# A change to a kernel

A Trainium2 kernel in raw Bass. Each change is traced through the code before it is run; then its result is given, and at the end why.

## The inputs

From the reference program:

~~~python
kernel_name = 'mk_vit_tower_postln_d1_tok_img1024_r4_8a078d'
~~~

The reference program's inputs, by name, type and shape:

~~~text
x: float32 [16, 3, 96, 96]
L0_tok_W: float32 [768, 256]
L0_attn_ln1_g: float32 [256]
L0_attn_ln1_b: float32 [256]
L0_attn_Wqkv: float32 [256, 768]
L0_attn_bqkv: float32 [768]
L0_attn_Wo: float32 [256, 256]
L0_attn_bo: float32 [256]
L0_attn_ln2_g: float32 [256]
L0_attn_ln2_b: float32 [256]
L0_attn_W1: float32 [256, 1024]
L0_attn_b1: float32 [1024]
L0_attn_W2: float32 [1024, 256]
L0_attn_b2: float32 [256]
L0_ffn_W1: float32 [8, 256, 1024]
L0_ffn_b1: float32 [8, 1024]
L0_ffn_W2: float32 [8, 1024, 256]
L0_ffn_b2: float32 [8, 256]
L0_ffn_Wr: float32 [256, 8]
L0_ffn_br: float32 [8]
~~~

## The kernel

This version passes the check below. Parts that the changes do not touch are left out, as marked.

~~~python
from contextlib import ExitStack
import numpy as np
import concourse.bass as bass
from concourse.bass import ds
from concourse import mybir
ALU = mybir.AluOpType
ACT = mybir.ActivationFunctionType
F32 = mybir.dt.float32
BF16 = mybir.dt.bfloat16
I32 = mybir.dt.int32
AX = mybir.AxisListType.X
P = 128
IMGS, SEQ, D, H, HD = 16, 36, 256, 16, 16
TOK = IMGS * SEQ
KT = D // P
TILES = [(t, min(P, TOK - t)) for t in range(0, TOK, P)]
NT = len(TILES)
PATCH_K = 3 * 16 * 16 // P
F = 1024
# ... lines 20 to 30 stand in the diff
HALF = 64
PER = 2
CAP = PER * SL
GP = P // SL
FG = F // GP
FIXED = E * PER
SPARE = max(k + (TOK - k * CAP - k) // SL for k in range(1, E + 1) if TOK >= k * (CAP + 1))
RF = FIXED // GP
RD = -(-SPARE // GP)
NR = RF + RD
# ... lines 41 to 44 left out
EXP_W = KT * F + FT * D
ROW_W = D + 2
EPS = 1e-5
NEG = -1e30
# ... lines 49 to 55 stand in the diff
        at += w
    return out, at
def shape_constants():
    lay, width = const_layout()
    c = np.zeros((P, width), np.float32)
    p = np.arange(P)
    def put(name, a):
        lo, hi = lay[name]
        c[:, lo:hi] = np.broadcast_to(a, (P,) + a.shape[1:]).reshape(P, hi - lo)
    put("ident", np.eye(P))
    put("headmask", ((p[:, None] % 64) // HD == np.arange(4)[None, :]).astype(np.float32))
    inv = 1.0 / 10000.0 ** (np.arange(0, HD, 2, dtype=np.float32) / np.float32(HD))
    pos = ((p[:, None] + P * np.arange(NT)[None, :]) % SEQ).astype(np.float32)
    ang = pos[:, :, None] * np.concatenate([inv, inv]).astype(np.float32)[None, None, :]
    sign = np.where(np.arange(HD) < HD // 2, -1.0, 1.0)
    put("cos", np.cos(ang))
    put("sin", np.sin(ang) * sign)
    put("before", (p[:, None] < p[None, :]).astype(np.float32))
    put("ones", np.ones((P, P)))
    vm = (p[:, None] // SEQ == np.arange(H)[None, :] % HG).astype(np.float32)
    put("vmask", np.repeat(vm, HD, axis=1))
    q = p % 64
# ... lines 78 to 83 stand in the diff
    put("spareno", np.repeat(np.arange(GP * RD), E)[None, :])
    put("slotno", np.arange(P)[None, :])
    put("tokid", np.stack([np.broadcast_to(p[:, None] + 1, (P, NT)), np.broadcast_to(P * np.arange(NT), (P, NT))], 2))
    put("eidx", np.arange(E)[None, :])
    put("home", CAP * np.arange(E)[None, :])
    put("away", RF * P - CAP - CAP * np.arange(E)[None, :])
    put("roundno", GP * np.arange(RD)[None, :])
    put("owner", (np.arange(FIXED) // PER)[None, :])
    put("part", np.where((p // SL != 1) & (p % SL < E), p % SL, -1)[:, None])
    return c
def tower(nc, xT_d, tokw_d, wqkv_d, wo_d, w1_d, w2_d, we_d, wr_d, rows_d, cols_d, eb_d, const_d, out_d):
    ctx = ExitStack()
    with ctx:
        def sb(name, shape, dt=F32):
            return ctx.enter_context(nc.sbuf_tensor(name, shape, dt))
        def sem(name):
            return ctx.enter_context(nc.semaphore(name))
        lay, cw = const_layout()
        const = sb("const", [P, cw])
        def cst(name):
            return const[:, lay[name][0]:lay[name][1]]
        ident = cst("ident")
        tok_dram = nc.dram_tensor("token_rows", [TOK + 1, ROW_W], F32, kind="Internal").ap()
        v_dram = nc.dram_tensor("v_scratch", [TOK, D], F32, kind="Internal").ap()
# ... lines 108 to 110 left out
        at = [0]
        def carve(n):
            at[0] += n
            assert at[0] <= (E - RES) * EXP_W
# ... lines 115 to 124 stand in the diff
        km = km_f.rearrange("p (t h n) -> p t h n", t=KT, h=4)
        xT = km_f[:, 0:PATCH_K * TOK].rearrange("p (k n) -> p k n", k=PATCH_K)
        wo = sb("wo", [P, KT, D])
        w1 = carve(KT * F).rearrange("p (k n) -> p k n", k=KT)
# ... lines 129 to 135 left out
        mid = sb("mid", [P, NT, D])
        pay = sb("pay", [P, NT, ROW_W])
        x2 = carve(NT * D).rearrange("p (i c) -> p i c", i=NT)
        nT = sb("nT", [P, KT, TOK])
        oT = nT
# ... lines 141 to 143 left out
        scr = sb("scr", [P, 6336 + 576 + 16])
        nrm = [x2, pay, pay]
        qk = scr[:, 0:1024].rearrange("p (b n) -> p b n", b=2)
        ropec = scr[:, 1024:2048].rearrange("p (b n) -> p b n", b=2)
# ... lines 148 to 156 stand in the diff
        ehT = scr[:, 2816:2816 + 2 * GP * FG].rearrange("p (b s n) -> p b s n", b=2, s=GP)
        xr = scr[:, 4864:4864 + NR * ROW_W].rearrange("p (r c) -> p r c", r=NR)
        perm = scr[:, 0:NT * P].rearrange("p (i n) -> p i n", i=NT)
        AW = NT * P // 2
        spots = [scr[:, NT * P + b * AW:NT * P + (b + 1) * AW] for b in range(2)]
# ... lines 162 to 177 left out
        tmp = sb("tmp", [P, GP * RD * E])
        table = sb("table", [P, 1])
        meta = sb("meta", [P, GP * RD])
        metai = sb("metai", [P, GP * RD + 1], I32)
# ... lines 182 to 184 left out
        more = sb("more", [P, RD + 1])
        row = sb("row", [P, NT])
        pos = sb("pos", [P, NT])
# ... lines 188 to 196 stand in the diff
        bank += [bank45[:, 0:512], bank45[:, 512:1024]]
        bank67 = ctx.enter_context(nc.psum_tensor("bank67", [P, 1024], F32))
        bank += [bank67[:, 0:512], bank67[:, 512:1024]]
        xt_in = [sem(f"xt_in{k}") for k in range(PATCH_K)]
        const_in = sem("const_in")
        rows_in = sem("rows_in")
# ... lines 203 to 209 stand in the diff
        half_ready = sem("half_ready")
        dve = sem("dve")
        pl = sem("pl")
        nrm_ready = [sem(f"nrm_ready{l}") for l in range(3)]
        nT_mm = [sem(f"nT_mm{l}") for l in range(3)]
        nT_ready = [sem(f"nT_ready{l}") for l in range(3)]
# ... lines 216 to 219 left out
        ropes_ready = sem("ropes_ready")
        rope_ready = sem("rope_ready")
        vt_ready = sem("vt_ready")
# ... lines 223 to 229 stand in the diff
        dif_ready = sem("dif_ready")
        prob_ready = sem("prob_ready")
# ... lines 232 to 237 stand in the diff
        x2_ready = sem("x2_ready")
        hx_ready = sem("hx_ready")
        up_mm = sem("up_mm")
# ... lines 241 to 297 left out
        def w1_of(e, g, k):
            at = e * EXP_W + (g * KT + k) * FG
            return we[:, at:at + FG]
        def w2_of(e, j):
            at = e * EXP_W + KT * F + j * D
# ... lines 303 to 307 left out
        def spare_w1_of(i, g, k):
            at = (g * KT + k) * FG
# ... lines 310 to 316 left out
        def _(sp):
# ... lines 318 to 322 left out
            sp.dma_start(rows[:, :], rows_d.broadcast_to((P, 5 * D + NT * E))).then_inc(rows_in, 16)
            sp.dma_start(wqkv[:, :, :], wqkv_d).then_inc(wqkv_in, 16)
            sp.dma_start(wo[:, :, :], wo_d).then_inc(mlp_in, 16)
            sp.dma_start(w1[:, :, :], w1_d).then_inc(mlp_in, 16)
            sp.dma_start(w2[:, :, :], w2_d).then_inc(mlp_in, 16)
            sp.dma_start(wr[:, :, :], wr_d).then_inc(mlp_in, 16)
            sp.wait_ge(blank_ready, 1)
            sp.dma_start(tok_dram[0:1, :], blank[:, :]).then_inc(rows_out, 16)
# ... lines 331 to 349 stand in the diff
            sp.wait_ge(hx_ready, NT)
            for e in range(E - 1, E):
                sp.dma_start(we[:, e * EXP_W:(e + 1) * EXP_W], we_d[e]).then_inc(we_in[e], 16)
            whole = TOK // P
# ... lines 354 to 356 left out
            sp.dma_start(tok_dram[1 + whole * P:, :], pay[0:TOK - whole * P, whole, :]).then_inc(rows_out, 16)
            def owner(k):
                return sp.value_load(metai[0:1, k:k + 1], min_val=0, max_val=E - 1)
            def spare_up(k, e):
                i, lo = k % (2 * GP), 0
                for dst in spare_homes[i]:
                    n = dst.shape[-1]
                    sp.dma_start(dst, we_d[ds(e, 1), :, lo:lo + n].rearrange("o p c -> (o p) c"))\
                        .then_inc(spare_w1[i], 16)
                    lo += n
            def spare_down(k, e):
                at = k % (2 * GP) * EXP_W + KT * F
# ... lines 369 to 413 left out
        def _(pe):
            def transpose_tile(l, i):
                t0, n = TILES[i]
                b = bank[(1 if l == 2 else 5) + i % 2]
                pe.wait_ge(nrm_ready[l], i + 1)
                if i >= 2:
                    pe.wait_ge(nT_ready[l], i - 1)
# ... lines 421 to 423 left out
            def embed(i, k):
                t0, n = TILES[i]
                at = 0 if i < NT - 1 else HALF * (k % 2)
# ... lines 427 to 438 left out
            for i in range(NT):
# ... lines 440 to 442 left out
                for k in range(PATCH_K // 3, PATCH_K):
                    if i == 0:
                        pe.wait_ge(xt_in[k], 32)
# ... lines 446 to 459 stand in the diff
                last.then_inc(qk_mm, 1)
            def project_v(i):
                t0, n = TILES[i]
                dst = bank[6 if i == NT - 1 else 2 * (i % 2) + 1]
                for k in range(KT):
                    last = pe.matmul(dst[0:n, 0:D], nT[:, k, t0:t0 + n], wqkv[:, k, 2 * D:3 * D],
                                     start=(k == 0), stop=(k == KT - 1))
                last.then_inc(v_mm, 1)
            def turn_qk(i):
                t0, n = TILES[i]
# ... lines 470 to 472 left out
                else:
                    pe.wait_ge(qT_ready, i)
                    pe.wait_ge(km_ready, i)
                for j, dst in enumerate((bank[4][:, 0:P], bank[4][:, P:2 * P], bank[7][:, 0:P], bank[4][:, 2 * P:3 * P])):
                    last = pe.transpose(dst[:, 0:n], ropec[0:n, i % 2, j * P:(j + 1) * P], ident[0:n, 0:n])
# ... lines 478 to 580 stand in the diff
                pe.wait_ge(nT_ready[1], -(-h1 // P))
                for j in range(FT):
                    q = s * FT + j
                    if q < 4:
                        pe.wait_ge(x2_ready, q + 1)
                    if FT - 1 - LATE <= q < FT - 1:
                        transpose_tile(1, NT - FT + 1 + q)
# ... lines 588 to 594 stand in the diff
                pe.wait_ge(hid_ready, FT if t0 + n <= PARTS[0][1] else 2 * FT)
                if i == 0:
                    pe.wait_ge(x2_ready, NT)
                if i == 1:
                    pe.wait_ge(nT_ready[1], NT)
                if i == NT - 1:
                    pe.wait_ge(rows_in, 16)
                    pe.matmul(bank[3][:, 0:NT * E], cst("ones")[0:1, :], rows[0:1, 5 * D:],
                              start=True, stop=False, skip_group_check=True)
                for j in range(FT):
                    at = 0 if i < NT - 1 else HALF * (j % 2)
                    step = 1 if i < NT - 1 else 2
                    last = pe.matmul(bank[(4 + i) % 8][at:at + n, 0:D], hidT[:, j, t0:t0 + n], w2[:, j, :],
                                     start=(j < step), stop=(j >= FT - step))
                last.then_inc(down_mm, 1)
            def logits(i):
                t0, n = TILES[i]
                pe.wait_ge(nT_ready[2], i + 1)
# ... lines 613 to 649 left out
            def number(q):
                pe.wait_ge(permb_ready, q + 1)
                dst = bank[5 if q < RF else 7][:, 2 * P + q:2 * P + q + 1]
# ... lines 653 to 748 left out
        def _(v):
            count = [0]
            def link(ins):
                count[0] += 1
                ins.then_inc(dve, 1)
                v.wait_ge(dve, count[0])
            def mark(ins):
# ... lines 756 to 763 left out
            def normalise(l, src, lo, hi):
# ... lines 765 to 767 left out
                for i in range(lo, hi):
                    n = TILES[i][1]
                    v.tensor_scalar(nrm[l][0:n, i, 0:D], src[0:n, i, :], mv[0:n, i, 0:1], nw[0:n, 1, i:i + 1],
                                    ALU.subtract, ALU.mult).then_inc(nrm_ready[l], 1)
            def empty_qk(i):
# ... lines 773 to 778 left out
                v.tensor_tensor(qk[0:n, i % 2, :], bank[2 * (i % 2)][0:n, :], rows[0:n, 0:2 * D],
                                ALU.add).then_inc(qk_ready, 1)
            def empty_v(i):
                n = TILES[i][1]
                src = bank[6 if i == NT - 1 else 2 * (i % 2) + 1]
                v.wait_ge(v_mm, i + 1)
                v.tensor_tensor(vt[0:n, i, :], src[0:n, 0:D], rows[0:n, 2 * D:3 * D],
                                ALU.add).then_inc(vt_ready, 1)
            def rotate(i):
# ... lines 788 to 792 left out
                s4 = ropes[0:n, i % 2, :].rearrange("p (h a c) -> p h a c", a=2, c=HD // 2)
# ... lines 794 to 798 left out
            def mask_keys(i):
                t0, n = TILES[i]
                v.wait_ge(qkT_mm, i + 1)
                src = bank[7][:, 0:n].rearrange("p (o n) -> p o n", o=1).broadcast_to((P, 4, n))
                hm = cst("headmask").rearrange("p (h o) -> p h o", o=1).broadcast_to((P, 4, n))
                v.tensor_tensor(km[:, 0, :, t0:t0 + n], src, hm, ALU.mult).then_inc(km_ready, 1)
            link(v.memset(mv[:, :, :], 1.0))
            link(v.memset(onehotb[:, :, :], 0.0))
            for lo, hi in ((0, 1), (1, 3), (3, NT)):
                for i in range(lo, hi):
                    if i == NT - 1:
                        n = TILES[i][1]
                        v.wait_ge(half_ready, 1)
                        v.tensor_tensor(res[0:n, i, :], bank[i][0:n, 0:D], res[0:n, i, :], ALU.add).then_inc(res_ready, 1)
                    v.wait_ge(res_ready, i + 1)
                    stats(res, i)
# ... lines 815 to 860 stand in the diff
                add_x2(i)
            normalise(1, x2, 2, NT)
            v.wait_ge(bias_in, 16 * 3)
            link(v.tensor_copy(biasb[:, :], bias[:, :]))
            for lo in (2 * SL, 3 * SL):
                link(v.tensor_tensor(bias[lo:, :], bias[lo:, :], biasb[lo:, :], ALU.subtract))
                link(v.tensor_copy(biasb[lo:, :], bias[lo:, :]))
            v.sem_inc(bias_split, 3)
            for lo, hi in ((0, 2), *((i, i + 1) for i in range(2, NT))):
                for i in range(lo, hi):
# ... lines 871 to 873 left out
                    link(v.tensor_tensor(mid[0:n, i, :], bank[(4 + i) % 8][0:n, 0:D], res[0:n, i, :], ALU.add))
# ... lines 875 to 879 left out
            v.tensor_copy(pay[:, :, D + 1], cst("tokno")).then_inc(pay_ready, 1)
# ... lines 881 to 885 left out
            top = lmax[:, :].rearrange("p (i o) -> p i o", o=1).broadcast_to(lgb)
            link(v.tensor_tensor(first[:, :, :], lgp, top, ALU.is_equal))
            v.tensor_tensor(lg[:, :, :], lgp, top, ALU.subtract).then_inc(shift_ready, 1)
# ... lines 889 to 899 left out
            v.reciprocal(pay[:, :, D], gate[:, :]).then_inc(pay_ready, 1)
# ... lines 901 to 913 left out
            def ask(q, where):
                if q >= len(permb):
                    v.wait_ge(tid_mm, q - len(permb) + 1)
                v.scalar_tensor_tensor(out=permb[q % len(permb)],
# ... lines 918 to 920 left out
                                       op0=ALU.add, op1=ALU.is_equal).then_inc(permb_ready, 1)
            def told(lo, hi):
                v.wait_ge(tid_mm, hi)
                v.tensor_copy(tidi[:, lo:hi], bank[5 if lo < RF else 7][:, 2 * P + lo:2 * P + hi]).then_inc(tid_ready, 1)
# ... lines 925 to 930 left out
            link(v.tensor_tensor(tb, counts.broadcast_to((P, E, GP * RD)), cst("thr").rearrange("p (e j) -> p e j", e=E),
                                 ALU.is_gt))
# ... lines 933 to 953 left out
            v.tensor_scalar(metai[:, 0:GP * RD], meta[:, :], float(E - 1), None, ALU.min).then_inc(meta_ready, 1)
# ... lines 955 to 959 left out
            v.tensor_scalar(mine[:, RF * P:NR * P].rearrange("p (s n) -> p s n", n=SL),
                            meta[:, :].rearrange("p (s o) -> p s o", o=1).broadcast_to((P, GP * RD, SL)),
                            cst("part"), None, ALU.is_equal).then_inc(slot_ready, 1)
# ... lines 963 to 976 left out
            def finish(r):
# ... lines 978 to 980 left out
                v.scalar_tensor_tensor(out=z, in0=bank[4 + r % 2][:, 0:D], scalar=xr[:, r, D:D + 1],
                                       in1=xr[:, r, 0:D], op0=ALU.mult, op1=ALU.add).then_inc(y_read, 1)
# ... lines 983 to 989 left out
                v.scalar_tensor_tensor(out=eti[:, o:o + 1], in0=xr[:, r, D + 1:D + 2], scalar=-1.0,
                                       in1=st[:, 12:13], op0=ALU.add, op1=ALU.add).then_inc(eout_ready, 1)
                v.tensor_scalar(eout[o], z, st[:, 6:7], st[:, 9:10], ALU.subtract, ALU.mult).then_inc(eout_ready, 1)
# ... lines 993 to 1013 left out
        def _(a):
            def keep_tokens(i):
                n = TILES[i][1]
                a.wait_ge(tok_mm, i + 1)
                if i < NT - 1:
                    a.activation(res[0:n, i, :], bank[i][0:n, 0:D], ACT.Copy).then_inc(res_ready, 1)
                else:
                    a.activation(res[0:n, i, :], bank[i][HALF:HALF + n, 0:D], ACT.Copy).then_inc(half_ready, 1)
            def affine_T(l, i, g, b):
                t0, n = TILES[i]
                a.wait_ge(nT_mm[l], i + 1)
                for k in range(KT):
                    last = a.activation(nT[:, k, t0:t0 + n], bank[5 + i % 2][:, k * P:k * P + n], ACT.Identity,
                                        scale=cols[:, g * KT + k:g * KT + k + 1],
                                        bias=cols[:, b * KT + k:b * KT + k + 1])
                last.then_inc(nT_ready[l], 1)
            def copy_qT(i):
                t0, n = TILES[i]
                a.wait_ge(qkT_mm, i + 1)
                for h in range(4):
                    a.activation(km[:, 1, h, t0:t0 + n], bank[4][:, 2 * P:2 * P + n], ACT.Copy,
                                 scale=cst("headmask")[:, h:h + 1])
                a.activation(qT[:, :, t0:t0 + n], bank[4][:, 0:2 * P].rearrange("p (t n) -> p t n", t=KT)[:, :, 0:n],
                             ACT.Copy).then_inc(qT_ready, 1)
# ... lines 1038 to 1043 left out
            for i in range(NT):
                if i + 2 < NT:
                    affine_T(0, i + 2, 0, 1)
                if i >= 2:
# ... lines 1048 to 1073 stand in the diff
                s, j = divmod(q, FT)
                h0, h1 = PARTS[s]
# ... lines 1076 to 1082 stand in the diff
                a.activation(nT[:, :, t0:t0 + n],
                             bank[1 + i % 2][:, 0:2 * P].rearrange("p (t n) -> p t n", t=KT)[:, :, 0:n], ACT.Copy)\
                    .then_inc(nT_ready[2], 1)
            a.wait_ge(shift_ready, 1)
            a.activation(lg[:, :, :], lg[:, :, :], ACT.Exp).then_inc(expl_ready, 1)
            a.activation(table[:, :], cst("ones")[:, 0:1], ACT.Gelu)
            def hidden(r):
                for s in range(GP):
# ... lines 1091 to 1093 left out
                    a.activation(eh[:, s, :], bank[s][:, 0:FG], ACT.Gelu).then_inc(eh_ready[s], 1)
            def keep_turned(r):
                a.wait_ge(turn_mm, r)
                a.activation(xeT[:, r % 2, :, :].rearrange("p k n -> p (k n)"), bank[6][:, 0:KT * P], ACT.Copy)\
                    .then_inc(turn_ready, 1)
            for k in range(KT):
                a.wait_ge(gather_mm, k + 1)
                a.activation(xeT[:, 0, k, :], bank[6 + k][:, 0:P], ACT.Copy).then_inc(gather_ready, 1)
# ... lines 1102 to 1111 left out
        def _(g):
            g.memset(blank[:, :], 0.0).then_inc(blank_ready, 1)
            g.wait_ge(const_in, 32)
            g.tensor_copy(beforeb[:, :], cst("before")).then_inc(bf_ready, 1)
            g.tensor_copy(onesb[:, :], cst("ones")).then_inc(bf_ready, 1)
# ... lines 1117 to 1123 stand in the diff
                ins.then_inc(pl, 1)
                g.wait_ge(pl, count[0])
            for i, (t0, n) in enumerate(TILES):
# ... lines 1127 to 1129 left out
                cs = cst("cos")[0:n, i * HD:(i + 1) * HD].rearrange("p (o c) -> p o c", o=1).broadcast_to((n, 2 * H, HD))
                g.tensor_tensor(ropec[0:n, i % 2, :].rearrange("p (h c) -> p h c", c=HD),
                                qk[0:n, i % 2, :].rearrange("p (h c) -> p h c", c=HD), cs, ALU.mult)\
                    .then_inc(ropec_ready, 1)
                g.wait_ge(ropec_ready, i + 1)
                g.wait_ge(ropes_ready, i + 1)
# ... lines 1136 to 1149 stand in the diff
                g.tensor_tensor(mid[0:n, i, :], res[0:n, i, :], rows[0:n, 3 * D:4 * D], ALU.add).then_inc(mid_ready, 1)
            g.wait_ge(qkT_mm, NT)
            g.memset(bias[:, :], 0.0).then_inc(bias_clear, 1)
            g.tensor_scalar(mine[:, 0:RF * P].rearrange("p (s n) -> p s n", n=SL),
                            cst("owner").rearrange("p (s o) -> p s o", o=1).broadcast_to((P, FIXED, SL)),
                            cst("part"), None, ALU.is_equal).then_inc(mine_ready, 1)
            g.wait_ge(nrm_ready[1], NT)
            g.wait_ge(x2_ready, NT)
            for i, (t0, n) in enumerate(TILES):
                link(g.tensor_tensor(res[0:n, i, :], res[0:n, i, :], x2[0:n, i, :], ALU.add))
                g.tensor_tensor(res[0:n, i, :], res[0:n, i, :], rows[0:n, 4 * D:5 * D], ALU.add).then_inc(hx_ready, 1)
# ... lines 1161 to 1174 left out
            def store(r):
                o = r % 3
                g.wait_ge(eout_ready, 2 * r + 2)
                g.indirect_dma_start(out_d, bass.IndirectOffsetOnAxis(eti[:, o:o + 1], 0), eout[o], None,
                                     bounds_check=TOK - 1, oob_is_err=False).then_inc(out_st[o], 16)
# ... lines 1180 to 1222 left out
~~~

## The check

Each version is built for the chip and then run in the instruction-level simulator with its race detector on. The run must end, and the outputs must be finite and agree with the reference within bounds. A version can fail by a data race, a semaphore race, a deadlock, NaN or inf, wrong values, a read of memory that it has not written, or a refusal by the build. The simulator fills memory that was never written with NaN and refuses most reads of bytes that still belong to an earlier tile.

## Change 1, to the kernel above

~~~diff
--- before.py
+++ after.py
@@ -20,11 +20,20 @@
 FT = F // P
 E = 8
 PAIRS = IMGS // 2
-EARLY_IMGS = 2 * P // SEQ // 2 * 2
+QI = 4
+QT = 32
+TQ = SEQ - QT
+TAIL = -1
+UNITS = [0, 1, 2, TAIL, 3]
+NU = len(UNITS)
+MAINS = [u for u in range(NU) if UNITS[u] != TAIL]
+TI = IMGS * TQ
+QZ = 8 * QT
+V_PARTS = {1: (0, 6), 2: (6, 10), 4: (10, IMGS)}
 HG = 2
 HP = H // HG
-PW = 2 * SEQ
 VW = HG * HD
+VS = VW + HG
 PARTS = ((0, 2 * P), (2 * P, TOK))
 LATE = NT - 2
 SL = 32
@@ -49,7 +58,7 @@
 def const_layout():
     at, out = 0, {}
     for name, w in (("ident", P), ("headmask", 4), ("cos", NT * HD), ("sin", NT * HD), ("before", P), ("ones", P),
-                    ("vmask", D), ("causal", 8 * SEQ), ("id64", 64), ("tokno", NT), ("tokid", 2 * NT), ("thr", E * GP * RD),
+                    ("vmask", D), ("causal", 8 * SEQ), ("id64", 64), ("idtail", QT), ("tokno", NT), ("tokid", 2 * NT), ("thr", E * GP * RD),
                     ("earlier", E * E), ("spareno", GP * RD * E), ("slotno", P), ("eidx", E), ("home", E),
                     ("away", E), ("roundno", RD), ("owner", FIXED), ("part", 1)):
         out[name] = (at, at + w)
@@ -78,6 +87,7 @@
     ca = np.where((q[:, None] < SEQ) & (np.arange(SEQ)[None, :] > q[:, None]), NEG, 0.0)
     put("causal", np.tile(ca, (1, 8)))
     put("id64", (q[:, None] == np.arange(64)[None, :]).astype(np.float32))
+    put("idtail", (q[:, None] == QT + np.arange(QT)[None, :] % TQ).astype(np.float32))
     put("tokno", p[:, None] + P * np.arange(NT)[None, :] + 1.0)
     put("thr", np.tile(CAP + SL * np.arange(GP * RD), E)[None, :])
     put("earlier", (np.arange(E)[None, :] < np.arange(E)[:, None]).astype(np.float32).reshape(1, -1))
@@ -115,10 +125,13 @@
             return early[:, at[0] - n:at[0]]
         dif = carve(2 * H * SEQ).rearrange("p (b n) -> p b n", b=2)
         prob = carve(2 * H * SEQ).rearrange("p (b n) -> p b n", b=2)
-        vb = carve(IMGS * D).rearrange("p (i g c) -> p i g c", i=IMGS, g=HP)
+        vb = carve(IMGS * HP * VS).rearrange("p (i g c) -> p i g c", i=IMGS, g=HP)
         vrep = carve(IMGS * D).rearrange("p (i c) -> p i c", i=IMGS)
         tokw = carve(PATCH_K * D).rearrange("p (k n) -> p k n", k=PATCH_K)
         wqkv = carve(KT * 3 * D).rearrange("p (k n) -> p k n", k=KT)
+        QZW = 2 * QZ + SEQ
+        qz = carve(KT * QZW).rearrange("p (t n) -> p t n", t=KT)
+        on = carve(2 * D).rearrange("p (b n) -> p b n", b=2)
         assert at[0] <= 4 * EXP_W
         at[0] = 4 * EXP_W
         km_f = carve(KT * 4 * TOK)
@@ -148,9 +161,8 @@
         ropes = scr[:, 2048:3072].rearrange("p (b n) -> p b n", b=2)
         bias = scr[:, 1024:1024 + BW]
         vt = mid
-        QTW = TOK + 32
-        qT = scr[:, 3584:3584 + KT * QTW].rearrange("p (t n) -> p t n", t=KT)
-        pT = scr[:, 4800:4800 + 2 * HP * PW].rearrange("p (b g n) -> p b g n", b=2, g=HP)
+        qT = scr[:, 3584:3584 + KT * TOK].rearrange("p (t n) -> p t n", t=KT)
+        pT = scr[:, 4800:4800 + 2 * HP * P].rearrange("p (b g n) -> p b g n", b=2, g=HP)
         hidT = scr[:, 2304:2304 + FT * TOK].rearrange("p (k n) -> p k n", k=FT)
         xeT = scr[:, 1280:1280 + 2 * KT * P].rearrange("p (b k n) -> p b k n", b=2, k=KT)
         eh = scr[:, 1792:1792 + GP * FG].rearrange("p (s n) -> p s n", s=GP)
@@ -188,9 +200,11 @@
         tokb = sb("tokb", [P, NT, 2], BF16)
         tidi = sb("tidi", [P, NR], I32)
         mx = sb("mx", [P, 2, H])
-        rinv = sb("rinv", [P, 2, KT * PW])
+        psum = sb("psum", [P, H])
+        rinv = sb("rinv", [P, H])
         caus = sb("caus", [P, 8 * SEQ], BF16)
         id64 = sb("id64b", [P, 64], BF16)
+        idtail = sb("idtailb", [P, QT], BF16)
         score = [ctx.enter_context(nc.psum_tensor(f"bank{b}{b + 1}", [P, 1024], F32)) for b in (0, 2)]
         bank = [score[b // 2][:, (b % 2) * 512:(b % 2 + 1) * 512] for b in range(4)]
         bank45 = ctx.enter_context(nc.psum_tensor("bank45", [P, 1024], F32))
@@ -203,7 +217,7 @@
         wqkv_in = sem("wqkv_in")
         mlp_in = sem("mlp_in")
         vt_out = [sem(f"vt_out{i}") for i in range(NT)]
-        vrep_in = [sem(f"vrep_in{s}") for s in range(2)]
+        vrep_in = {i: sem(f"vrep_in{i}") for i in V_PARTS}
         out_st = [sem(f"out_st{o}") for o in range(3)]
         tok_mm = sem("tok_mm")
         res_ready = sem("res_ready")
@@ -223,7 +237,8 @@
         qkT_mm = sem("qkT_mm")
         qT_ready = sem("qT_ready")
         km_ready = sem("km_ready")
-        qpad_ready = sem("qpad_ready")
+        qz_clear = sem("qz_clear")
+        qz_ready = sem("qz_ready")
         mask_ready = sem("mask_ready")
         vb_ready = sem("vb_ready")
         score_mm = sem("score_mm")
@@ -232,6 +247,11 @@
         pT_mm = sem("pT_mm")
         pT_ready = sem("pT_ready")
         av_mm = sem("av_mm")
+        norm_ready = sem("norm_ready")
+        y_taken = sem("y_taken")
+        on_ready = sem("on_ready")
+        on_mm = sem("on_mm")
+        ones_ready = sem("ones_ready")
         oT_ready = sem("oT_ready")
         mid_ready = sem("mid_ready")
         wo_mm = sem("wo_mm")
@@ -331,19 +351,18 @@
             for i, (t0, n) in enumerate(TILES):
                 sp.wait_ge(vt_ready, i + 1)
                 sp.dma_start(v_dram[t0:t0 + n, :], vt[0:n, i, :]).then_inc(vt_out[i], 16)
-                if i in (2, NT - 1):
-                    part = 0 if i == 2 else 1
-                    lo, hi = (0, EARLY_IMGS) if part == 0 else (EARLY_IMGS, IMGS)
-                    for t in range(2) if part == 0 else range(2, NT):
+                if i in V_PARTS:
+                    lo, hi = V_PARTS[i]
+                    for t in range(lo * SEQ // P, i + 1):
                         sp.wait_ge(vt_out[t], 16)
                     for j in range(HG):
                         sp.dma_start(vrep[SEQ * j:SEQ * (j + 1), lo:hi, :],
                                      v_dram.rearrange("(i k) c -> k i c", k=SEQ)[:, lo:hi, :])\
-                            .then_inc(vrep_in[part], 16)
+                            .then_inc(vrep_in[i], 16)
             sp.wait_ge(bias_clear, 1)
             for q in (0, 2, 3):
                 sp.dma_start(bias[q * SL:q * SL + E, :], eb_d).then_inc(bias_in, 16)
-            sp.wait_ge(av_mm, PAIRS)
+            sp.wait_ge(av_mm, NU)
             for e in range(E - 1):
                 sp.dma_start(we[:, e * EXP_W:(e + 1) * EXP_W], we_d[e]).then_inc(we_in[e], 16)
             sp.wait_ge(up_mm, 2 * FT)
@@ -446,14 +465,15 @@
                     embed(i, k)
             def project_qk(i):
                 t0, n = TILES[i]
-                pe.wait_ge(nT_ready[0], i + 1)
+                pe.wait_ge(nT_ready[0], min(i, 3) + 1 if i < NT - 1 else NT)
                 if i == 0:
                     pe.wait_ge(wqkv_in, 16)
                 if i < 2:
                     pe.wait_ge(res_ready, 2 * i + 2)
                 if i >= 2:
                     pe.wait_ge(qk_ready, i - 1)
-                    pe.wait_ge(vt_ready, i - 1)
+                if i == 2:
+                    pe.wait_ge(vt_ready, 1)
                 for k in range(KT):
                     last = pe.matmul(bank[2 * (i % 2)][0:n, :], nT[:, k, t0:t0 + n], wqkv[:, k, 0:2 * D],
                                      start=(k == 0), stop=(k == KT - 1))
@@ -478,103 +498,145 @@
                 last.then_inc(qkT_mm, 1)
             transpose_tile(0, 1)
             for i in range(NT):
+                if i == 3:
+                    pe.wait_ge(vt_ready, 2)
+                    project_v(3)
+                    pe.wait_ge(nT_ready[0], NT)
+                    project_v(4)
                 project_qk(i)
-                if i < NT - 1:
+                if i < 3:
                     project_v(i)
                 if i + 2 < NT:
                     transpose_tile(0, i + 2)
                 if i >= 2:
                     turn_qk(i - 2)
-            def scores(p):
-                tiles = -(-min((2 * p + 1) * SEQ + 64, TOK) // P)
+            def scores(u):
+                pair = score[u % 2]
+                done = TOK if UNITS[u] == TAIL else (UNITS[u] + 1) * QI * SEQ
+                tiles = -(-done // P)
                 pe.wait_ge(qT_ready, tiles)
                 pe.wait_ge(km_ready, tiles)
-                if p == 0:
-                    pe.wait_ge(mask_ready, 2)
+                if u == 0:
+                    pe.wait_ge(mask_ready, 3)
                     pe.wait_ge(qk_ready, NT)
-                    pe.wait_ge(vt_ready, NT - 1)
-                if p == PAIRS - 1:
-                    pe.wait_ge(qpad_ready, 1)
-                if p >= 2:
-                    pe.wait_ge(dif_ready, p - 1)
-                for half in range(2):
-                    r = slice(64 * half, 64 * half + 64)
-                    for im in range(2):
-                        pe.matmul(bank[2 * (p % 2) + half][64 * im:64 * im + 64, 0:8 * SEQ], id64[r, :], caus[r, :],
-                                  start=True, stop=False, skip_group_check=True)
-                for t in range(KT):
+                    pe.wait_ge(vt_ready, NT)
+                if u >= 2:
+                    pe.wait_ge(dif_ready, u - 1)
+                if UNITS[u] == TAIL:
+                    pe.wait_ge(qz_ready, 2)
                     for half in range(2):
                         r = slice(64 * half, 64 * half + 64)
-                        for im in range(2):
-                            q0 = (2 * p + im) * SEQ
-                            last = pe.matmul(bank[2 * (p % 2) + half][64 * im:64 * im + 64,
-                                                                      t * 4 * SEQ:(t + 1) * 4 * SEQ],
-                                             qT[r, t, q0:q0 + 64], km[r, t, :, q0:q0 + SEQ],
-                                             start=False, stop=True, skip_group_check=True)
+                        for c in range(0, P, QT):
+                            pe.matmul(pair[c:c + QT, half * 512:half * 512 + 4 * SEQ], idtail[r, :], caus[r, 0:4 * SEQ],
+                                      start=True, stop=False, skip_group_check=True)
+                    for i8 in range(8):
+                        for t in range(KT):
+                            for half in range(2):
+                                r = slice(64 * half, 64 * half + 64)
+                                for grp in range(2):
+                                    im, c = 8 * grp + i8, 64 * t + QT * grp
+                                    last = pe.matmul(pair[c:c + QT, half * 512:half * 512 + 4 * SEQ],
+                                                     qz[r, t, im * QT:(im + 1) * QT], km[r, t, :, im * SEQ:(im + 1) * SEQ],
+                                                     start=False, stop=(i8 == 7), skip_group_check=True)
+                else:
+                    for half in range(2):
+                        r = slice(64 * half, 64 * half + 64)
+                        for c in range(QI):
+                            pe.matmul(pair[c * QT:(c + 1) * QT, half * 512:half * 512 + 8 * SEQ], id64[r, 0:QT], caus[r, :],
+                                      start=True, stop=False, skip_group_check=True)
+                    for t in range(KT):
+                        for half in range(2):
+                            r = slice(64 * half, 64 * half + 64)
+                            for c in range(QI):
+                                q0 = (QI * UNITS[u] + c) * SEQ
+                                at = half * 512 + t * 4 * SEQ
+                                last = pe.matmul(pair[c * QT:(c + 1) * QT, at:at + 4 * SEQ],
+                                                 qT[r, t, q0:q0 + QT], km[r, t, :, q0:q0 + SEQ],
+                                                 start=False, stop=True, skip_group_check=True)
                 last.then_inc(score_mm, 1)
-            def turn_probs(p):
-                pe.wait_ge(prob_ready, p + 1)
-                if p >= 1:
-                    pe.wait_ge(pT_ready, p)
+            def turn_probs(u):
+                if UNITS[u] == TAIL:
+                    pe.wait_ge(norm_ready, 1)
+                else:
+                    pe.wait_ge(prob_ready, u + 1)
+                if u >= 1:
+                    pe.wait_ge(pT_ready, u)
                 else:
                     pe.wait_ge(nT_ready[0], NT)
                     pe.wait_ge(qT_ready, NT)
                     pe.wait_ge(km_ready, NT)
-                for g in range(HP):
+                for g in range(HP // 2 if UNITS[u] == TAIL else HP):
                     last = pe.transpose(bank45[0:HG * SEQ, g * P:(g + 1) * P],
-                                        prob[:, p % 2, g * HG * SEQ:(g + 1) * HG * SEQ], ident)
+                                        prob[:, u % 2, g * HG * SEQ:(g + 1) * HG * SEQ], ident)
                 last.then_inc(pT_mm, 1)
-            def values(p):
-                b = bank[6 + p % 2]
-                pe.wait_ge(pT_ready, p + 1)
-                pe.wait_ge(vb_ready, p + 1)
-                if p == 0:
-                    pe.wait_ge(vt_ready, NT)
-                if p >= 2:
-                    pe.wait_ge(oT_ready, p - 1)
-                same = cst("vmask")[0:HG * SEQ, 0:VW]
-                for t in range(KT):
-                    for im in range(2):
-                        for g in range(4):
-                            pe.matmul(b[g * VW:(g + 1) * VW, t * PW + im * SEQ:t * PW + (im + 1) * SEQ],
-                                      vb[0:HG * SEQ, 2 * p + im, 4 * t + g, :],
-                                      pT[0:HG * SEQ, p % 2, 4 * t + g, im * SEQ:(im + 1) * SEQ],
-                                      start=True, stop=True)
-                    for g in range(4):
-                        last = pe.matmul(b[g * VW:(g + 1) * VW, (KT + t) * PW:(KT + t + 1) * PW], same,
-                                         pT[0:HG * SEQ, p % 2, 4 * t + g, :], start=True, stop=True)
+            def turn_out(u):
+                m = MAINS.index(u)
+                pe.wait_ge(on_ready, m + 1)
+                if u >= 1:
+                    pe.wait_ge(oT_ready, u)
+                else:
+                    pe.wait_ge(km_ready, NT)
+                for hf in range(KT):
+                    last = pe.transpose(bank[7][:, hf * P:(hf + 1) * P], on[:, m % 2, hf * P:(hf + 1) * P], ident)
+                last.then_inc(on_mm, 1)
+            def values(u):
+                b = bank[6]
+                pe.wait_ge(pT_ready, u + 1)
+                pe.wait_ge(vb_ready, PAIRS if UNITS[u] == TAIL else 2 * UNITS[u] + 2)
+                if u == 0:
+                    pe.wait_ge(ones_ready, 1)
+                else:
+                    pe.wait_ge(y_taken, u)
+                if UNITS[u] == TAIL:
+                    for hf in range(KT):
+                        for im in range(IMGS):
+                            for j in range(4):
+                                t, pair = divmod(j, 2)
+                                last = pe.matmul(b[j * VW:(j + 1) * VW, hf * TI + im * TQ:hf * TI + (im + 1) * TQ],
+                                                 vb[0:HG * SEQ, im, 4 * hf + j, 0:VW],
+                                                 pT[0:HG * SEQ, u % 2, 2 * hf + pair, 64 * t + im * TQ:64 * t + (im + 1) * TQ],
+                                                 start=True, stop=True)
+                else:
+                    for g in range(HP):
+                        for c in range(QI):
+                            last = pe.matmul(b[c * QT:(c + 1) * QT, g * VS:(g + 1) * VS],
+                                             pT[0:HG * SEQ, u % 2, g, c * QT:(c + 1) * QT],
+                                             vb[0:HG * SEQ, QI * UNITS[u] + c, g, :], start=True, stop=True)
                 last.then_inc(av_mm, 1)
             def out_proj(i):
                 t0, n = TILES[i]
+                dst = bank[(2, 3, 0, 1, 4)[i]]
                 if i == 0:
                     pe.wait_ge(mlp_in, 64)
-                    pe.wait_ge(dif_ready, PAIRS)
-                if i == 3:
-                    pe.wait_ge(pT_ready, PAIRS)
-                pe.wait_ge(oT_ready, -(-(t0 + n) // (2 * SEQ)))
+                if i < 2:
+                    pe.wait_ge(dif_ready, NU - 1)
+                elif i < 4:
+                    pe.wait_ge(dif_ready, NU)
+                else:
+                    pe.wait_ge(pT_ready, NU)
+                pe.wait_ge(oT_ready, NU - 1 if i < 3 else NU)
                 for k in range(KT):
-                    last = pe.matmul(bank[i][0:n, 0:D], oT[:, k, t0:t0 + n], wo[:, k, :],
+                    last = pe.matmul(dst[0:n, 0:D], oT[:, k, t0:t0 + n], wo[:, k, :],
                                      start=(k == 0), stop=(k == KT - 1))
                 last.then_inc(wo_mm, 1)
-            project_v(NT - 1)
             turn_qk(NT - 2)
             scores(0)
             scores(1)
             turn_qk(NT - 1)
-            scores(2)
-            turn_probs(0)
-            for p in range(2, PAIRS):
-                if p >= 3:
-                    scores(p)
-                turn_probs(p - 1)
-                values(p - 2)
-            values(PAIRS - 2)
-            turn_probs(PAIRS - 1)
-            out_proj(0)
-            values(PAIRS - 1)
-            for i in range(1, NT):
-                out_proj(i)
-            pe.wait_ge(oT_ready, PAIRS)
+            for u in range(NU):
+                turn_probs(u)
+                if u - 1 in MAINS:
+                    turn_out(u - 1)
+                if u + 2 < NU:
+                    scores(u + 2)
+                if u == NU - 1:
+                    out_proj(0)
+                values(u)
+            out_proj(1)
+            out_proj(2)
+            turn_out(NU - 1)
+            out_proj(3)
+            out_proj(4)
             transpose_tile(1, 0)
             transpose_tile(1, 1)
             for s, (h0, h1) in enumerate(PARTS):
@@ -588,7 +650,7 @@
                     if q >= 4:
                         pe.wait_ge(hid_ready, q - 3)
                     for k in range(KT):
-                        last = pe.matmul(bank[q % 4][:, 0:h1 - h0], w1[:, k, j * P:(j + 1) * P],
+                        last = pe.matmul(bank[(q + 2) % 4][:, 0:h1 - h0], w1[:, k, j * P:(j + 1) * P],
                                          nT[:, k, h0:h1], start=(k == 0), stop=(k == KT - 1))
                     last.then_inc(up_mm, 1)
             for i, (t0, n) in enumerate(TILES):
@@ -815,46 +877,68 @@
                 normalise(0, res, lo, hi)
             v.wait_ge(const_in, 32)
             for i in range(NT):
+                if i == 3:
+                    empty_v(3)
+                    empty_v(4)
                 empty_qk(i)
-                if i < NT - 1:
+                if i < 3:
                     empty_v(i)
                 rotate(i)
                 if i >= 2:
                     mask_keys(i - 2)
-            empty_v(NT - 1)
             mask_keys(NT - 2)
-            def soft_in(p):
-                v.wait_ge(score_mm, p + 1)
-                if p >= 2:
-                    v.wait_ge(prob_ready, p - 1)
-                s4 = score[p % 2][:, :].rearrange("p (b n) -> p b n", b=2)[:, :, 0:8 * SEQ]\
+            def soft_in(u):
+                n = 4 if UNITS[u] == TAIL else 8
+                v.wait_ge(score_mm, u + 1)
+                if u >= 2:
+                    v.wait_ge(prob_ready, u - 1)
+                s4 = score[u % 2][:, :].rearrange("p (b n) -> p b n", b=2)[:, :, 0:n * SEQ]\
                     .rearrange("p b (h k) -> p b h k", k=SEQ)
-                link(v.tensor_reduce(mx[:, p % 2, :].rearrange("p (b h) -> p b h", b=2), s4, AX, ALU.max))
-                v.tensor_tensor(dif[:, p % 2, :].rearrange("p (b h k) -> p b h k", b=2, k=SEQ), s4,
-                                mx[:, p % 2, :].rearrange("p (b h o) -> p b h o", b=2, o=1)
-                                .broadcast_to((P, 2, 8, SEQ)), ALU.subtract).then_inc(dif_ready, 1)
-            def soft_out(p):
-                v.wait_ge(av_mm, p + 1)
-                b = bank[6 + p % 2]
-                link(v.reciprocal(rinv[:, p % 2, :], b[:, KT * PW:2 * KT * PW]))
-                v.tensor_tensor(oT[:, :, p * PW:(p + 1) * PW], b[:, 0:KT * PW].rearrange("p (t n) -> p t n", t=KT),
-                                rinv[:, p % 2, :].rearrange("p (t n) -> p t n", t=KT), ALU.mult).then_inc(oT_ready, 1)
+                top = mx[:, u % 2, 0:2 * n]
+                link(v.tensor_reduce(top.rearrange("p (b h) -> p b h", b=2), s4, AX, ALU.max))
+                v.tensor_tensor(dif[:, u % 2, 0:2 * n * SEQ].rearrange("p (b h k) -> p b h k", b=2, k=SEQ), s4,
+                                top.rearrange("p (b h o) -> p b h o", b=2, o=1).broadcast_to((P, 2, n, SEQ)),
+                                ALU.subtract).then_inc(dif_ready, 1)
+            def norm_tail(u):
+                n = H // 2
+                p3 = prob[:, u % 2, 0:n * SEQ].rearrange("p (h k) -> p h k", k=SEQ)
+                v.wait_ge(prob_ready, u + 1)
+                link(v.tensor_reduce(psum[:, 0:n], p3, AX, ALU.add))
+                link(v.reciprocal(psum[:, 0:n], psum[:, 0:n]))
+                v.tensor_tensor(p3, p3, psum[:, 0:n].rearrange("p (h o) -> p h o", o=1).broadcast_to((P, n, SEQ)),
+                                ALU.mult).then_inc(norm_ready, 1)
+            def soft_out(u):
+                m = MAINS.index(u)
+                v.wait_ge(av_mm, u + 1)
+                if m >= 2:
+                    v.wait_ge(on_mm, m - 1)
+                b = bank[6][:, 0:HP * VS].rearrange("p (g c) -> p g c", c=VS)
+                link(v.reciprocal(rinv[:, :].rearrange("p (g h) -> p g h", h=HG), b[:, :, VW:VS]))
+                v.tensor_tensor(on[:, m % 2, :].rearrange("p (g h d) -> p g h d", g=HP, h=HG),
+                                b[:, :, 0:VW].rearrange("p g (h d) -> p g h d", h=HG),
+                                rinv[:, :].rearrange("p (g h o) -> p g h o", h=HG, o=1).broadcast_to((P, HP, HG, HD)),
+                                ALU.mult).then_inc(on_ready, 1)
+                v.sem_inc(y_taken, 1)
             def add_x2(i):
                 n = TILES[i][1]
                 v.wait_ge(wo_mm, i + 1)
                 v.wait_ge(mid_ready, i + 1)
-                v.tensor_tensor(x2[0:n, i, :], bank[i][0:n, 0:D], mid[0:n, i, :], ALU.add).then_inc(x2_ready, 1)
+                v.tensor_tensor(x2[0:n, i, :], bank[(2, 3, 0, 1, 4)[i]][0:n, 0:D], mid[0:n, i, :],
+                                ALU.add).then_inc(x2_ready, 1)
                 v.wait_ge(x2_ready, i + 1)
                 stats(x2, i)
             soft_in(0)
             mask_keys(NT - 1)
-            for p in range(1, PAIRS + 2):
-                if p < PAIRS:
-                    soft_in(p)
-                if p == PAIRS + 1:
-                    add_x2(0)
-                if p >= 2:
-                    soft_out(p - 2)
+            soft_in(1)
+            soft_in(2)
+            soft_out(0)
+            soft_in(3)
+            soft_out(1)
+            norm_tail(3)
+            soft_in(4)
+            soft_out(2)
+            add_x2(0)
+            soft_out(4)
             add_x2(1)
             normalise(1, x2, 0, 2)
             for i in range(2, NT):
@@ -1048,26 +1132,49 @@
                     copy_qT(i - 2)
             copy_qT(NT - 2)
             copy_qT(NT - 1)
-            def exps(p):
-                a.wait_ge(dif_ready, p + 1)
-                if p >= 2:
-                    a.wait_ge(pT_mm, p - 1)
-                a.activation(prob[:, p % 2, :], dif[:, p % 2, :], ACT.Exp, scale=float(HD) ** -0.5)\
+            def spread_tails(grp):
+                a.activation(qz[:, :, grp * QZ:grp * QZ + 8 * SEQ].rearrange("p t (i c) -> p t i c", c=SEQ)[:, :, :, 0:TQ],
+                             qT[:, :, grp * 8 * SEQ:(grp + 1) * 8 * SEQ]
+                             .rearrange("p t (i c) -> p t i c", c=SEQ)[:, :, :, QT:SEQ], ACT.Copy).then_inc(qz_ready, 1)
+            def exps(u):
+                n = (H // 2 if UNITS[u] == TAIL else H) * SEQ
+                a.wait_ge(dif_ready, u + 1)
+                if u >= 2:
+                    a.wait_ge(pT_mm, u - 1)
+                a.activation(prob[:, u % 2, 0:n], dif[:, u % 2, 0:n], ACT.Exp, scale=float(HD) ** -0.5)\
                     .then_inc(prob_ready, 1)
-            def copy_pT(p):
-                a.wait_ge(pT_mm, p + 1)
-                if p >= 2:
-                    a.wait_ge(av_mm, p - 1)
-                a.activation(pT[0:HG * SEQ, p % 2, :, :].rearrange("p g (i n) -> p (g i) n", i=2),
-                             bank45[0:HG * SEQ, :].rearrange("p (g n) -> p g n", n=64)[:, :, 0:SEQ],
+            def copy_pT(u):
+                n = HP // 2 if UNITS[u] == TAIL else HP
+                a.wait_ge(pT_mm, u + 1)
+                if u >= 2:
+                    a.wait_ge(av_mm, u - 1)
+                a.activation(pT[0:HG * SEQ, u % 2, 0:n, :].rearrange("p g n -> p (g n)"), bank45[0:HG * SEQ, 0:n * P],
                              ACT.Copy).then_inc(pT_ready, 1)
-            for p in range(PAIRS + 1):
-                if p >= 2:
-                    copy_pT(p - 1)
-                if p < PAIRS:
-                    exps(p)
-                if p == 1:
-                    copy_pT(0)
+            def copy_oT(u):
+                if UNITS[u] == TAIL:
+                    a.wait_ge(av_mm, u + 1)
+                    a.activation(oT[:, :, :].rearrange("p t (i c) -> p t i c", c=SEQ)[:, :, :, QT:SEQ],
+                                 bank[6][:, 0:KT * TI].rearrange("p (t i q) -> p t i q", t=KT, i=IMGS), ACT.Copy)                        .then_inc(oT_ready, 1)
+                    a.wait_ge(oT_ready, u + 1)
+                    a.sem_inc(y_taken, 1)
+                else:
+                    m, lo = MAINS.index(u), QI * UNITS[u] * SEQ
+                    a.wait_ge(on_mm, m + 1)
+                    a.activation(oT[:, :, lo:lo + QI * SEQ].rearrange("p t (i c) -> p t i c", c=SEQ)[:, :, :, 0:QT],
+                                 bank[7][:, 0:KT * P].rearrange("p (t i q) -> p t i q", t=KT, i=QI), ACT.Copy)                        .then_inc(oT_ready, 1)
+            exps(0)
+            a.wait_ge(qT_ready, NT)
+            a.wait_ge(qz_clear, 1)
+            for grp in range(2):
+                spread_tails(grp)
+            exps(1)
+            for u in range(NU):
+                copy_pT(u)
+                if u >= 1:
+                    copy_oT(u - 1)
+                if u + 2 < NU:
+                    exps(u + 2)
+            copy_oT(NU - 1)
             for i in range(NT - LATE):
                 affine_T(1, i, 2, 3)
             for q in range(2 * FT):
@@ -1076,7 +1183,7 @@
                 if FT - 1 - LATE <= q < FT - 1:
                     affine_T(1, NT - FT + 1 + q, 2, 3)
                 a.wait_ge(up_mm, q + 1)
-                a.activation(hidT[:, j, h0:h1], bank[q % 4][:, 0:h1 - h0], ACT.Gelu,
+                a.activation(hidT[:, j, h0:h1], bank[(q + 2) % 4][:, 0:h1 - h0], ACT.Gelu,
                              bias=cols[:, 4 * KT + j:4 * KT + j + 1]).then_inc(hid_ready, 1)
             for i, (t0, n) in enumerate(TILES):
                 a.wait_ge(nT_mm[2], i + 1)
@@ -1117,7 +1224,11 @@
             g.tensor_copy(tokb[:, :, :].rearrange("p i c -> p (i c)"), cst("tokid")).then_inc(bf_ready, 1)
             g.tensor_copy(caus[:, :], cst("causal")).then_inc(mask_ready, 1)
             g.tensor_copy(id64[:, :], cst("id64")).then_inc(mask_ready, 1)
-            g.memset(qT[:, :, TOK:QTW], 0.0).then_inc(qpad_ready, 1)
+            g.tensor_copy(idtail[:, :], cst("idtail")).then_inc(mask_ready, 1)
+            g.memset(qz[:, :, :], 0.0).then_inc(qz_clear, 1)
+            mark = cst("vmask")[0:HG * SEQ, 0:VW].rearrange("p (o h d) -> p o h d", o=1, d=HD)[:, :, :, 0]
+            g.tensor_copy(vb[0:HG * SEQ, :, :, VW:VS].rearrange("p i g h -> p (i g) h"),
+                          mark.broadcast_to((HG * SEQ, IMGS * HP, HG))).then_inc(ones_ready, 1)
             count = [0]
             def link(ins):
                 count[0] += 1
@@ -1136,14 +1247,13 @@
                 g.tensor_tensor(ropec[0:n, i % 2, :], ropec[0:n, i % 2, :], ropes[0:n, i % 2, :],
                                 ALU.add).then_inc(rope_ready, 1)
             R = HG * SEQ
-            vm = cst("vmask")[0:R, :].rearrange("p (i c) -> p i c", i=1).broadcast_to((R, 2, D))
+            vm = cst("vmask")[0:R, :].rearrange("p (i g c) -> p i g c", i=1, g=HP).broadcast_to((R, 2, HP, VW))
             for p in range(PAIRS):
-                if p == 0:
-                    g.wait_ge(vrep_in[0], 16 * HG)
-                if 2 * p == EARLY_IMGS:
-                    g.wait_ge(vrep_in[1], 16 * HG)
-                g.tensor_tensor(vb[0:R, 2 * p:2 * p + 2, :, :].rearrange("p i g c -> p i (g c)"),
-                                vrep[0:R, 2 * p:2 * p + 2, :], vm, ALU.mult)\
+                for i, (lo, hi) in V_PARTS.items():
+                    if 2 * p == lo:
+                        g.wait_ge(vrep_in[i], 16 * HG)
+                g.tensor_tensor(vb[0:R, 2 * p:2 * p + 2, :, 0:VW],
+                                vrep[0:R, 2 * p:2 * p + 2, :].rearrange("p i (g c) -> p i g c", g=HP), vm, ALU.mult)\
                     .then_inc(vb_ready, 1)
             for i, (t0, n) in enumerate(TILES):
                 g.wait_ge(res_ready, i + 1)
~~~

### Trace

1. Hunks in order.
- Constants: QI=4, QT=32, TQ=4, UNITS=[0,1,2,TAIL,3], NU=5, MAINS=[0,1,2,4], TI=64, QZ=256, V_PARTS, VS=34.
- Const layout: `idtail` added, 32 columns.
- Carves: `vb` widened to VS; `qz` and `on` added in the region under `4 * EXP_W`.
- `scr`: `qT` loses its pad, `pT` becomes 2×8×128. New `psum`, `idtailb`; `rinv` becomes `[P, H]`.
- Semaphores: `vrep_in` dict, `qz_clear`, `qz_ready`, `norm_ready`, `y_taken`, `on_ready`, `on_mm`, `ones_ready`.
- SP: `vrep` in three parts; the expert loads wait `av_mm` 5.
- PE: `project_v(3)` and `(4)` moved; scores, turns, values and out_proj rewritten; up-projection banks become (q+2)%4.
- DVE: soft_in, norm_tail, soft_out, add_x2 banks.
- ACT: spread_tails, exps, copy_pT, copy_oT.
- Pool: `idtail`, `qz` memset, ones columns in `vb`, masked `vb`.

2. Does the carve fit? EXP_W = 2·1024 + 8·256 = 4096, so the limit is 16384 words. dif 1152, prob 1152 (2304), vb 16·8·34=4352 (6656), vrep 4096 (10752), tokw 1536 (12288), wqkv 1536 (13824), qz 2·548=1096 (14920), on 512 (15432). It fits. `on` occupies 14920 to 15431 of `early`. In `scr`, qT ends at 3584+1152=4736 and pT at 4800+2048=6848, below 6928.

3. Moved projections. At i=3 `project_v(3)` uses bank 3, last holding V tile 1; `pe.wait_ge(vt_ready, 2)` covers it. `project_v(4)` uses bank 6, last used by transpose 3; `pe.wait_ge(nT_ready[0], NT)` covers it, and transpose 4 was issued at i=2. V tile 2 reuses bank 1 after `vt_ready` 1. DVE takes 3 and 4 before `empty_qk(3)`, the PE order. No cycle.

4. V parts. Part 1 needs 216 rows, stored by tiles 0 and 1. Part 2 needs rows 216 to 359, tiles 1 and 2. Part 4 starts at row 360 and waits tiles 2 to 4. Each part has its own semaphore, awaited at its full 32. The `vb` thresholds are 2, 4, 6, then 8 for the tail and 8 for the last unit, enough pairs each time.

5. Do the tail queries land in the right rows? The writer puts image i8 of a group at columns 36·i8 to 36·i8+3; the reader takes the window from 32·i8. Inside the window that is 4·i8 to 4·i8+3: 0 first, 28 to 31 for i8=7. Other columns are zero from the memset, gated by `a.wait_ge(qz_clear, 1)`. Row 64t+4·im holds the image, and `idtail` selects causal row 32+m%4. One start per bank and quadrant clears the bits, then all eight images accumulate. Closed.

6. Head pairing. Main units use prob order (half, t, h), so group g meets `vb` group g. In the tail, prob group 2·half+pair at rows 64t meets `vb[4 * hf + j]` with j=2t+pair, the same V pair. The 34-wide V gives sums in columns 32 and 33, and `on` is divided by them; the tail is divided in `norm_tail`. The last main query slice ends at 540+32=572, inside 576.

7. Deadlock check. u=0: turn_probs(0), scores(2) after dif 1, values(0). u=1: turn_probs(1), turn_out(0) needs soft_out(0), which follows soft_in(2), whose scores are issued. scores(3) needs dif 2. ACT at u=1 runs copy_oT(0), then exps(3) after soft_in(3). norm_tail gets prob 4. At u=4, out_proj(0) needs oT 4, which ACT supplies after copy_pT(4), already turned. soft_out(4) needs `on_mm` 2, and turn_out(4) needs oT 4. All move.

8. Is `v.sem_inc(y_taken, 1)` too early? It follows the DVE read of bank 6 with no wait, and the Trainium skill's PSUM page says a sequencer increment after an engine instruction is not a completion signal. However, before values(1), (2) and (3) the PE passes turn_out(u-1), whose `pe.wait_ge(on_ready, m + 1)` counts the completed DVE instruction. Values(4) needs y_taken 4, whose tail share ACT gives after `a.wait_ge(oT_ready, u + 1)`. Closed for bank 6.

9. out_proj banks. Tiles 0 and 1 use banks 2 and 3, freed by dif 4 (the tail unit, score[1]). Tiles 2 and 3 use banks 0 and 1, freed by dif 5. Bank 4 waits `pT_ready` 5. Up-projections q=0..3 use banks 2,3,0,1 after x2 1..4, the matching order. Transpose (1,1) enters bank 6 after turn_out(4)'s on_ready 4. ACT's later nT writes follow nT_mm[1], issued after the out_proj reads.

10. The new lifetime of `on`. SP does `sp.wait_ge(av_mm, NU)` and then `for e in range(E - 1): sp.dma_start(we[:, e * EXP_W:(e + 1) * EXP_W], ...)`. Is `on` inside a written expert slot? The lines defining `early` are left out. The printed bound `(E - RES) * EXP_W` and the division at 4·EXP_W place the carves in the expert buffer. `w1` and `x2` lie at carve words 20992 to 24319 and are still needed after these loads; only the last slot is delayed, by up_mm and hx_ready. That fits `early` starting at slot 2, putting `w1` at word 29184 of `we`, in slot 7, and `on` at 23112 to 23623, in slot 5. A start at slot 0 would put `on` in slot 3, also in the loop.

11. Who touches `on` after av_mm reaches 5? That value is given by values(4). Only then does soft_out(4) pass `v.wait_ge(av_mm, u + 1)` and write `on[:, 1, :]` (m=3), and turn_out(4) reads it on the PE after on_ready 4. SP is released by the same av_mm 5 and waits neither on_ready nor on_mm. Its slot load therefore writes those bytes with nothing ordering it against the DVE write or the PE transpose. Previously the last result went straight from PSUM into oT, so av_mm sufficed for the inputs of values. Slot loads on a queue give no order against DVE or PE. The suspicion stands.

12. Other carved buffers at that point: dif, prob, vb, qz, wqkv and km have had their last readers before values(4) completes. Only `on` is exposed.

13. Weighing: shapes, banks and wait counts hold, and no stall is met. The unordered pair, expert load against the last use of `on`, exists on every schedule, whether or not the DMA bytes arrive in time to corrupt values. It rests on `early` aliasing the expert buffer, which the printed bounds support strongly. The forecast is a data race reported by the detector.

Verdict before the run: it fails with a data race (chance of passing: 7 in 100).

### Result

The version failed with a data race.

~~~text
RaceCondition: Single-core race (core 0)
READ(nT) without proper synchronization with prior op WRITE(nT) which is Activation instruction #12, but this READ is only synchronized with Activation instructions through #11.
Prior Instruction I-3095 : ACT Activation wait:S[nT_mm0]>=4 out=[dt.float32@nT_set+384:[[1152, 128], [1, 128]]] in=[dt.float32@bank67_set:[[1024, 128], [1, 128]], dt.float32@cols_set+2:[[16, 128], [1, 1]], dt.float32@cols_set:[[16, 128], [1, 1]], 0] func=ActivationFunctionType.Identity 
Current Instruction I-545 :  PE Matmult wait:S[vt_ready]>=2 out=[dt.float32@bank23_set+512:[[1024, 128], [1, 256]]] in=[dt.float32@expert_w_set+20992:[[32768, 128], [1, 256]], dt.float32@nT_set+384:[[1152, 128], [1, 128]]] start_tensor_calc=True stop_tensor_calc=False tile_size=(128, 128) tile_position=(0, 0) 
~~~

## Trying a fix

The prior ACT write, behind `nT_mm0` >= 4, starts at nT+384, so it is `affine_T(0, 3)`. The current PE matmul reads nT+384 behind `vt_ready` >= 2: it is `project_v(3)`. The change moved that call ahead of `project_qk(3)`, whose wait used to cover it; the PE has counted only three tiles, and `pe.wait_ge(nT_ready[0], NT)` comes afterwards. A wait for 4 must precede the call. The PE input expert_w+20992 also settles step 10: wqkv's V columns start at carve word 12800, so `early` starts at 8192 and `on` at 23112, in slot 5. The load after `av_mm` 5 is thus unordered with `soft_out(4)` and `turn_out(4)`, as step 11 says. `on_mm` 4 marks the last read of `on`.

~~~diff
--- before.py
+++ after.py
@@ -364,4 +364,5 @@
                 sp.dma_start(bias[q * SL:q * SL + E, :], eb_d).then_inc(bias_in, 16)
             sp.wait_ge(av_mm, NU)
+            sp.wait_ge(on_mm, len(MAINS))
             for e in range(E - 1):
                 sp.dma_start(we[:, e * EXP_W:(e + 1) * EXP_W], we_d[e]).then_inc(we_in[e], 16)
@@ -501,4 +502,5 @@
                 if i == 3:
                     pe.wait_ge(vt_ready, 2)
+                    pe.wait_ge(nT_ready[0], 4)
                     project_v(3)
                     pe.wait_ge(nT_ready[0], NT)
~~~

Tile 3 was transposed at i=1 and ACT turns it out without needing a later PE step, so the wait for 4 cannot stall. `turn_out(4)` raises `on_mm` to 4 and needs no expert load, so SP cannot close a cycle; it also follows values(4) on the PE. Both known unordered pairs are then closed. The remaining risk is a further fault in the rewritten attention that the early stop hid, perhaps around left-out lines. Chance of passing: 79 in 100.

The patched version passed the check.

The pass confirms that the two added waits together satisfy the check; the patched version was not run on a chip. The `nT` wait is the whole cure for the reported pair. The `on_mm` hunk was not tested alone, so no run proves its need. Placed before the loop, it also holds back the loads of slots 0 to 4, which never touch `on`, and gives up their overlap with `turn_out(4)`. A wait inside the loop, just before `e` reaches 5, would suffice.

## Why change 1 failed

The rule is that of the Trainium skill's architecture overview: engines run in parallel and order only through semaphores, so a cross-engine read needs a wait that covers its writer. Before the change, `pe.wait_ge(nT_ready[0], i + 1)` did that. The same rule governs `on`: a load over a buffer whose last reader is an engine must wait for that reader. A chip is exposed too and could project stale `nT` into V; no chip run shows it.

The trace in hindsight. The verdict of a data race was right, but steps 10 and 11 rested it on `on` against the expert load, which is not the reported pair. By the code that is a second exposure, which the first stop hid.

Step 3 checked only the banks of the moved `project_v(3)` and missed its `nT` operand. Step 13, "wait counts hold", is false: at that call the PE has waited for 3 on `nT_ready[0]` where tile 3 needs 4.

Step 10 rested on left-out lines for the start of `early`; the message's offset bears out its slot 2. The patched version orders both pairs, and neither wait was run alone.

To carry over. When a read is hoisted above a neighbour that held its input wait, recount the semaphore of every operand at the new place, as well as the wait for the destination bank.
